# A change to a kernel

A Trainium2 kernel in Tile. Each change is traced through the code before it is run; then its result is given, and at the end why.

## The inputs

From the reference program:

~~~python
kernel_name = 'mk_macaron_d1_jaxref_r8_ac37a9'
_drawn_inputs = setup_inputs
def setup_inputs(seed: int=0):
    np.random.seed(seed)
    _w = jnp.asarray
    def _L0_attn_setup():
        import jax, jax.numpy as jnp
        import numpy as np
        D_MODEL = 128
        NUM_HEADS = 16
        D_K = D_MODEL // NUM_HEADS
        BATCH, SEQ = (2, 256)
        key = jax.random.key(seed)
        k = jax.random.split(key, 5)
        std = np.sqrt(2.0 / (D_MODEL + D_MODEL)).astype(np.float32)
        return {'x': jax.random.normal(k[0], (BATCH, SEQ, D_MODEL), dtype=jnp.float32), 'WQ': jax.random.normal(k[1], (D_MODEL, D_MODEL), dtype=jnp.float32) * std, 'WK': jax.random.normal(k[2], (D_MODEL, D_MODEL), dtype=jnp.float32) * std, 'WV': jax.random.normal(k[3], (D_MODEL, D_MODEL), dtype=jnp.float32) * std, 'WO': jax.random.normal(k[4], (D_MODEL, D_MODEL), dtype=jnp.float32) * std}
    _L0_attn_in = _L0_attn_setup()
    def _L0_ffn_setup():
        import jax, jax.numpy as jnp
        import numpy as np
        B, T, D, H, E, TOPK = (2, 256, 128, 256, 8, 2)
        key = jax.random.key(seed)
        ks = jax.random.split(key, 5)
        s_in = 1.0 / np.sqrt(D)
        s_hid = 1.0 / np.sqrt(H)
        return {'x': jax.random.normal(ks[0], (B, T, D), dtype=jnp.float32), 'gate_w': jax.random.normal(ks[1], (E, D), dtype=jnp.float32) * s_in, 'w1': jax.random.normal(ks[2], (E, H, D), dtype=jnp.float32) * s_in, 'w2': jax.random.normal(ks[3], (E, D, H), dtype=jnp.float32) * s_hid, 'w3': jax.random.normal(ks[4], (E, H, D), dtype=jnp.float32) * s_in}
    _L0_ffn_in = _L0_ffn_setup()
    _d = {'L0_attn_x': _L0_attn_in['x'], 'L0_attn_WQ': _L0_attn_in['WQ'], 'L0_attn_WK': _L0_attn_in['WK'], 'L0_attn_WV': _L0_attn_in['WV'], 'L0_attn_WO': _L0_attn_in['WO'], 'L0_ffn_gate_w': _L0_ffn_in['gate_w'], 'L0_ffn_w1': _L0_ffn_in['w1'], 'L0_ffn_w2': _L0_ffn_in['w2'], 'L0_ffn_w3': _L0_ffn_in['w3']}
    _x0 = _d['L0_attn_x']
    _d['L0_attn_x'] = jax.random.normal(jax.random.fold_in(jax.random.key(seed), 1), (16, 256, 128), dtype=_x0.dtype)
    del _x0
    return _d
def setup_inputs(seed=0):
    import zlib
    import numpy as np
    out = dict(_drawn_inputs(seed))
    spreads = {}
    factors = {}
    for name, (base, spread) in spreads.items():
        noise = np.random.default_rng([zlib.crc32(name.encode()), seed]).standard_normal(out[name].shape)
        drawn = base * np.exp(spread * noise) if base else spread * noise
        out[name] = jnp.asarray(drawn.astype(out[name].dtype))
    for name, factor in factors.items():
        out[name] = (out[name] * factor).astype(out[name].dtype)
    return out
~~~

## The kernel

This version passes the check below.

~~~python
import itertools
from contextlib import ExitStack
import concourse.bass as bass
import concourse.tile as tile
from concourse import mybir
from concourse.bass import ts
from concourse.masks import make_identity
from concourse._compat import with_exitstack
FP = mybir.dt.float32
BF = mybir.dt.bfloat16
I32 = mybir.dt.int32
AF = mybir.ActivationFunctionType
ALU = mybir.AluOpType
AX = mybir.AxisListType
PSUM = bass.MemoryType.PSUM
P = 128
NB, SEQ, D = 16, 256, 128
NH, DK = 16, 8
NE, NHID = 8, 256
NHC = NHID // P
NG = NH // 4
SET = (0, 0, 0, 1)
AT = (0, DK + 1, 2 * (DK + 1), 0)
BLK = 512
NBLK = NB * SEQ // BLK
TPB = BLK // P
NT = NB * SEQ // P
EPS = 1e-5
NHALF = 2
HBLK = NBLK // NHALF
HT = NT // NHALF
JG = 3
NJG = 13
NJ = JG * NJG
MASKED = -1e30
@with_exitstack
def macaron_kernel(
    ctx: ExitStack,
    tc: tile.TileContext,
    x: bass.AP,
    wq: bass.AP,
    wk: bass.AP,
    wv: bass.AP,
    wo: bass.AP,
    gate_w: bass.AP,
    w1: bass.AP,
    w3: bass.AP,
    w2: bass.AP,
    out: bass.AP,
):
    nc = tc.nc
    const = ctx.enter_context(tc.tile_pool(name="const", bufs=1))
    xpool = ctx.enter_context(tc.tile_pool(name="xpool", bufs=1))
    tpool = ctx.enter_context(tc.tile_pool(name="tpool", bufs=2))
    work = ctx.enter_context(tc.tile_pool(name="work", bufs=2))
    small = ctx.enter_context(tc.tile_pool(name="small", bufs=3))
    xs = []
    for t in range(NBLK):
        xs.append(xpool.tile([P, TPB, D], FP, tag=f"x{t}", name=f"x{t}"))
    def load_x(h):
        for t in range(h * HBLK, (h + 1) * HBLK):
            nc.sync.dma_start(
                out=xs[t], in_=x[ts(t, BLK), :].rearrange("(c p) d -> p c d", p=P)
            )
    sorted_x = [tc.dram_tile([NJ * P, D], FP, name=f"sorted_x{h}") for h in range(NHALF)]
    sorted_y = [tc.dram_tile([NJ * P, D], FP, name=f"sorted_y{h}") for h in range(NHALF)]
    zeros = const.tile([P, NJG * D], FP)
    nc.vector.memset(zeros, 0.0)
    def clear(h):
        rows = sorted_x[h].rearrange("(p c) d -> p (c d)", p=P)
        for n in range(JG):
            nc.sync.dma_start(out=rows[:, ts(n, NJG * D)], in_=zeros)
    gw_sb = const.tile([D, NE], FP)
    nc.scalar.dma_start(out=gw_sb, in_=gate_w)
    load_x(0)
    clear(0)
    load_x(1)
    w13_sb = const.tile([D, NE, 2, NHID], FP)
    w2_sb = const.tile([P, NHC, NE, D], FP)
    w13_f = w13_sb.rearrange("d e w h -> d (e w h)")
    w2_f = w2_sb.rearrange("p c e d -> p (c e d)")
    for n, w in enumerate((w1, w3)):
        nc.sync.dma_start(out=w13_sb[:, :, n, :], in_=w.rearrange("d (e h) -> d e h", h=NHID))
    nc.sync.dma_start(out=w2_sb, in_=w2)
    clear(1)
    wq_in = const.tile([D, NG, 4, 32], FP)
    wk_in = const.tile([D, NG, 4, 32], FP)
    wv_sb = const.tile([D, D], FP)
    wo_sb = const.tile([D, D], FP)
    nc.sync.dma_start(out=wq_in.rearrange("d g i c -> d (g i c)"), in_=wq)
    nc.sync.dma_start(out=wk_in.rearrange("d g i c -> d (g i c)"), in_=wk)
    nc.sync.dma_start(out=wv_sb, in_=wv)
    nc.sync.dma_start(out=wo_sb, in_=wo)
    ident = const.tile([P, P], FP)
    make_identity(nc, ident)
    ident_b = const.tile([P, P], BF)
    nc.vector.tensor_copy(ident_b, ident)
    mask_f = const.tile([P, P], FP)
    nc.gpsimd.memset(mask_f, 0.0)
    nc.gpsimd.affine_select(
        out=mask_f,
        in_=mask_f,
        compare_op=ALU.is_ge,
        fill=MASKED,
        base=0,
        pattern=[[-1, P]],
        channel_multiplier=1,
    )
    mask_two = const.tile([P, 2, P], BF)
    for i in range(2):
        nc.vector.tensor_copy(mask_two[:, i, :], mask_f)
    mask_qk = mask_two.rearrange("p i c -> p (i c)")
    rows4 = ident.rearrange("p (i c) -> p i c", c=32)
    own4 = const.tile([P, 4], FP)
    k_bias = const.tile([P, 2], FP)
    nc.vector.tensor_reduce(own4, rows4[:, :, DK : 3 * (DK + 1) : DK + 1], AX.X, ALU.add)
    nc.vector.tensor_reduce(k_bias[:, 0:1], own4, AX.X, ALU.add, negate=True)
    nc.vector.tensor_reduce(k_bias[:, 1:2], ident[:, DK::32], AX.X, ALU.add, negate=True)
    q_own = const.tile([P, NG], FP)
    for j in range(NG):
        nc.vector.tensor_reduce(own4, rows4[:, :, AT[j] : AT[j] + DK], AX.X, ALU.add)
        nc.vector.tensor_reduce(q_own[:, j : j + 1], own4, AX.X, ALU.add)
    neg_half = const.tile([P, TPB], FP)
    nc.gpsimd.memset(neg_half, -0.5)
    rank = const.tile([P, HT, NE], FP)
    for e in range(NE):
        nc.gpsimd.memset(rank[:, :, e], float(NE - e))
    ones_b = const.tile([P, P], BF)
    nc.vector.memset(ones_b, 1.0)
    before_f = const.tile([P, P], FP)
    nc.gpsimd.memset(before_f, 1.0)
    nc.gpsimd.affine_select(
        out=before_f,
        in_=before_f,
        compare_op=ALU.is_gt,
        fill=0.0,
        base=0,
        pattern=[[1, P]],
        channel_multiplier=-1,
    )
    before_b = const.tile([P, P], BF)
    nc.vector.tensor_copy(before_b, before_f)
    zero8 = const.tile([P, NE], FP)
    nc.vector.memset(zero8, 0.0)
    scans = []
    for i in range(2):
        sc = const.tile([P, NE + HT, NE], FP, tag=f"scan{i}", name=f"scan{i}")
        nc.vector.memset(sc, 0.0)
        scans.append(sc)
    jgrid_i = const.tile([1, NJG * 4, NE], I32)
    nc.gpsimd.iota(
        jgrid_i, pattern=[[JG, NJG], [1, 4], [0, NE]], base=0, channel_multiplier=0
    )
    jgrid = const.tile([1, NJG * 4, NE], FP)
    nc.vector.tensor_copy(jgrid, jgrid_i)
    logits = const.tile([P, NT, NE], FP)
    def moments(t):
        return finished(moments_in_steps(t))
    def finished(steps):
        while True:
            try:
                next(steps)
            except StopIteration as e:
                return e.value
    def moments_in_steps(t):
        xt = xs[t]
        st = small.tile([P, TPB, 6], FP, tag="bnst", name="st")
        mv = small.tile([P, TPB, 2], FP, tag="bnmv", name="mv")
        for c in range(TPB):
            if c == TPB // 2:
                yield
            nc.vector.bn_stats(st[:, c, :], xt[:, c, :])
            nc.vector.bn_aggr(mv[:, c, :], st[:, c, :])
        ve = small.tile([P, TPB], FP, tag="ve", name="ve")
        nc.vector.tensor_scalar(ve, mv[:, :, 1], EPS, None, ALU.add)
        rstd = small.tile([P, TPB], FP, tag="rstd", name="rstd")
        nc.gpsimd.tensor_tensor(rstd, ve, neg_half, ALU.pow)
        return mv, rstd
    def normed_by(t, mv, rstd):
        xn = xpool.tile([P, TPB, D], FP, tag=f"xn{t}", name=f"xn{t}")
        for c in range(TPB):
            nc.vector.tensor_scalar(
                xn[:, c, :],
                xs[t][:, c, :],
                mv[:, c, 0:1],
                rstd[:, c : c + 1],
                ALU.subtract,
                ALU.mult,
            )
        return xn
    def norm_in_steps(t):
        mv, rstd = yield from moments_in_steps(t)
        yield
        return normed_by(t, mv, rstd)
    def transposed(t, xn, ps):
        pt = ps.tile([P, BLK], FP, tag="misc", name="pt")
        for c in range(TPB):
            nc.tensor.transpose(pt[:, ts(c, P)], xn[:, c, :], ident)
        xnT = tpool.tile([D, BLK], FP, tag=f"xnT{t % 2}", name=f"xnT{t}")
        nc.scalar.copy(xnT, pt)
        return xnT
    def gate_logits(t, xnT, ps):
        pl = ps.tile([P, TPB, NE], FP, tag="misc", name="pl")
        for c in range(TPB):
            nc.tensor.matmul(
                out=pl[:, c, :], lhsT=xnT[:, ts(c, P)], rhs=gw_sb, start=True, stop=True
            )
        nc.vector.tensor_copy(logits[:, ts(t, TPB), :], pl)
    def route(h, ps):
        return finished(route_in_steps(h, ps))
    def route_in_steps(h, ps):
        full = [P, HT, NE]
        lg = logits[:, ts(h, HT), :]
        def new(name, shape=full, dt=FP, bufs=2):
            return work.tile(shape, dt, tag=f"g_{name}", name=name, bufs=bufs)
        def over(v):
            return v.unsqueeze(2).to_broadcast(full)
        def first_max(v, n):
            m = new(f"m{n}", [P, HT])
            nc.vector.tensor_reduce(m, v, AX.X, ALU.max)
            r = new(f"r{n}")
            nc.vector.tensor_tensor(r, v, over(m), ALU.is_equal)
            nc.vector.tensor_tensor(r, r, rank, ALU.mult)
            rm = new(f"rm{n}", [P, HT])
            nc.vector.tensor_reduce(rm, r, AX.X, ALU.max)
            hot = new(f"hot{n}")
            nc.vector.tensor_tensor(hot, r, over(rm), ALU.is_equal)
            return m, hot
        m1, hot1 = first_max(lg, 1)
        yield
        rest = new("rest")
        nc.vector.scalar_tensor_tensor(rest, hot1, -3.0e38, lg, ALU.mult, ALU.add)
        m2, hot2 = first_max(rest, 2)
        yield
        both = new("both", full, BF)
        nc.vector.tensor_tensor(both, hot1, hot2, ALU.add)
        bf = both.rearrange("p t e -> p (t e)")
        pc = ps.tile([P, HT, NE], FP, tag="misc", name="pc")
        nc.tensor.matmul(
            out=pc.rearrange("p t e -> p (t e)"), lhsT=ones_b, rhs=bf, start=True, stop=True
        )
        pos = ps.tile([P, HT, NE], FP, tag="misc", name="pos")
        nc.tensor.matmul(
            out=pos.rearrange("p t e -> p (t e)"), lhsT=before_b, rhs=bf, start=True, stop=True
        )
        yield
        src = scans[0]
        nc.vector.tensor_copy(src[:, NE:, :], pc)
        for n in range(4):
            dst = scans[(n + 1) % 2]
            s = 1 << n
            nc.vector.tensor_tensor(
                dst[:, NE:, :], src[:, NE:, :], src[:, NE - s : NE - s + HT, :], ALU.add
            )
            src = dst
        yield
        count = src[:, NE + HT - 1, :]
        ci = new("ci", [P, NE], I32)
        nc.vector.tensor_scalar(ci, count, float(P - 1), None, ALU.add)
        nc.vector.tensor_scalar(ci, ci, 7, None, ALU.arith_shift_right)
        nt = new("nt", [P, NE])
        nc.vector.tensor_copy(nt, ci)
        upto = new("upto", [P, NE])
        nc.vector.tensor_tensor_scan(upto, nt, zero8, 0.0, ALU.add, ALU.add)
        base = new("base", [P, NE])
        nc.vector.tensor_tensor(base, upto, nt, ALU.subtract)
        row = new("row")
        nc.vector.scalar_tensor_tensor(
            row,
            base.unsqueeze(1).to_broadcast(full),
            float(P),
            src[:, NE - 1 : NE - 1 + HT, :],
            ALU.mult,
            ALU.add,
        )
        nc.vector.tensor_tensor(row, row, pos, ALU.add)
        yield
        rows = new("rows", [P, 2, HT])
        pick = new("pick")
        for n, hot in enumerate((hot1, hot2)):
            nc.vector.tensor_tensor(pick, hot, row, ALU.mult)
            nc.vector.tensor_reduce(rows[:, n, :], pick, AX.X, ALU.add)
        rowi = new("rowi", [P, 2, HT], I32)
        nc.vector.tensor_copy(rowi, rows)
        yield
        past = new("past", [1, NJG * 4, NE])
        nc.vector.tensor_tensor(
            past, jgrid, upto[0:1, :].unsqueeze(1).to_broadcast([1, NJG * 4, NE]), ALU.is_ge
        )
        ej = new("ej", [1, NJG * 4])
        nc.vector.tensor_reduce(ej, past, AX.X, ALU.add)
        eji = new("eji", [1, NJG * 4], I32)
        nc.vector.tensor_scalar(eji, ej, float(NE - 1), None, ALU.min)
        d = new("d", [P, HT])
        nc.vector.tensor_tensor(d, m2, m1, ALU.subtract)
        ex = new("ex", [P, HT])
        nc.scalar.activation(ex, d, AF.Exp)
        den = new("den", [P, HT])
        nc.vector.tensor_scalar(den, ex, 2.0, 2.0, ALU.mult, ALU.add)
        c = new("c", [P, 2, HT])
        nc.vector.reciprocal(c[:, 0, :], den)
        nc.vector.tensor_tensor(c[:, 1, :], ex, c[:, 0, :], ALU.mult)
        return rowi, eji, c
    def scatter(h, xns, rowi):
        key = f"scatter{h}{groups[h]}"
        groups[h] += 1
        for t in range(HT):
            for n in range(2):
                i = nc.gpsimd.indirect_dma_start(
                    out=sorted_x[h],
                    out_offset=bass.IndirectOffsetOnAxis(ap=rowi[:, n, t : t + 1], axis=0),
                    in_=xns[t // TPB][:, t % TPB, :],
                    in_offset=None,
                )
                apart(i, key)
                yield
    groups = [0] * NHALF
    def apart(i, key):
        tc.declare_no_dep(i.ins, group=key, reason="rows of their own")
        tc.add_to_no_dep_group(key, i.ins)
    def experts(h, eji, ps_x, ps_h, ps_t, ps_y):
        loaded, xTs, hs, gs, gTs, es = {}, {}, {}, {}, {}, {}
        ys = {}
        def load(g):
            xg = work.tile([P, JG, D], FP, tag="xg", name="xg", bufs=3)
            nc.sync.dma_start(
                out=xg, in_=sorted_x[h][ts(g, JG * P), :].rearrange("(c p) d -> p c d", p=P)
            )
            loaded[g] = xg
        def turn(g):
            px = ps_x.tile([P, JG, P], FP, tag="x", name="px")
            xg = loaded.pop(g)
            for c in range(JG):
                nc.tensor.transpose(px[:, c, :], xg[:, c, :], ident)
            xT = work.tile([D, JG, P], FP, tag="xgT", name="xgT", bufs=2)
            nc.scalar.copy(xT, px)
            xTs[g] = xT
            _, es[g] = nc.values_load_multi_w_load_instructions(
                eji[0:1, 4 * g : 4 * g + JG],
                engines=[mybir.EngineType.PE],
                min_val=0,
                max_val=NE - 1,
                skip_runtime_bounds_check_because="the values are held within the experts",
            )
        def hidden(j):
            g, c = divmod(j, JG)
            ph = ps_h.tile([P, 2, NHID], FP, tag="h", name="ph")
            nc.tensor.matmul(
                out=ph.rearrange("p w h -> p (w h)"),
                lhsT=xTs[g][:, c, :],
                rhs=w13_f[:, bass.ds(es[g][c] * (2 * NHID), 2 * NHID)],
                start=True,
                stop=True,
            )
            gt = work.tile([P, NHID], FP, tag="gt", name="gt", bufs=4)
            nc.scalar.activation(gt, ph[:, 0, :], AF.Silu)
            gs[j] = gt
            return ph
        def gated(j, ph):
            nc.vector.tensor_tensor(gs[j], gs[j], ph[:, 1, :], ALU.mult)
        def flip(j):
            pt = ps_t.tile([P, NHC, P], FP, tag="t", name="pgt")
            gt = gs.pop(j)
            for hc in range(NHC):
                nc.tensor.transpose(pt[:, hc, :], gt[:, ts(hc, P)], ident)
            gT = work.tile([P, NHC, P], FP, tag="gT", name="gT", bufs=3)
            nc.vector.tensor_copy(gT, pt)
            gTs[j] = gT
            return gT
        def project(j):
            g, c = divmod(j, JG)
            if c == 0:
                ys[g] = ps_y.tile([P, JG, D], FP, tag="y", name="py")
            gT = gTs.pop(j)
            for hc in range(NHC):
                nc.tensor.matmul(
                    out=ys[g][:, c, :],
                    lhsT=gT[:, hc, :],
                    rhs=w2_f[:, bass.ds(es[g][c] * D + hc * (NE * D), D)],
                    start=(hc == 0),
                    stop=(hc == NHC - 1),
                )
            if c == JG - 1:
                yg = work.tile([P, JG, D], FP, tag="yg", name="yg", bufs=3)
                nc.scalar.copy(yg, ys.pop(g))
                nc.sync.dma_start(
                    out=sorted_y[h][ts(g, JG * P), :].rearrange("(c p) d -> p c d", p=P), in_=yg
                )
        load(0)
        load(1)
        turn(0)
        for j in range(NJ + 3):
            ph = hidden(j) if j < NJ else None
            if j < NJ and j % JG == 0:
                g = j // JG
                if g + 2 < NJG:
                    load(g + 2)
                if g + 1 < NJG:
                    turn(g + 1)
            gT = flip(j - 2) if 0 <= j - 2 < NJ else None
            if ph is not None:
                gated(j, ph)
            if 0 <= j - 3:
                project(j - 3)
            yield gT
    def combine(h, rowi, c, after_block):
        late = []
        def add():
            t, n, yt = late.pop(0)
            b, k = divmod(t, TPB)
            xt = xs[h * HBLK + b]
            nc.vector.scalar_tensor_tensor(
                xt[:, k, :], yt, c[:, n, t : t + 1], xt[:, k, :], ALU.mult, ALU.add
            )
            if k == TPB - 1 and n == 1:
                after_block(h * HBLK + b)
        for t in range(HT):
            for n in range(2):
                yt = work.tile([P, D], FP, tag="yt", name="yt", bufs=8)
                nc.gpsimd.indirect_dma_start(
                    out=yt,
                    out_offset=None,
                    in_=sorted_y[h],
                    in_offset=bass.IndirectOffsetOnAxis(ap=rowi[:, n, t : t + 1], axis=0),
                )
                late.append((t, n, yt))
                if len(late) > 4:
                    add()
                yield
        while late:
            add()
    tick = const.tile([P, 1], FP)
    def step_after(result, transfers):
        nc.gpsimd.tensor_copy(tick, result)
        next(transfers, None)
    def ffn(routes, beside, between=lambda: None):
        with (
            tc.tile_pool(name="ps_x", bufs=2, space=PSUM) as ps_x,
            tc.tile_pool(name="ps_h", bufs=2, space=PSUM) as ps_h,
            tc.tile_pool(name="ps_t", bufs=2, space=PSUM) as ps_t,
            tc.tile_pool(name="ps_y", bufs=2, space=PSUM) as ps_y,
        ):
            for h, (_, eji, _) in enumerate(routes):
                with tc.manual_schedule(
                    engines={
                        mybir.EngineType.PE,
                        mybir.EngineType.Pool,
                        mybir.EngineType.DVE,
                        mybir.EngineType.Activation,
                    }
                ):
                    for j, gT in enumerate(experts(h, eji, ps_x, ps_h, ps_t, ps_y)):
                        if gT is not None:
                            step_after(gT[:, 0, 0:1], beside[h])
                        if h == 0 and j == 4:
                            between()
                for _ in beside[h]:
                    pass
    def attention(transfers):
        with (
            tc.tile_pool(name="ps_s", bufs=1, space=PSUM) as ps_s,
            tc.tile_pool(name="ps_o", bufs=1, space=PSUM) as ps_o,
            tc.tile_pool(name="ps_m", bufs=2, space=PSUM) as ps_m,
        ):
            NP = NH // 2
            normed, ahead, xns, routes = {}, {}, [], []
            qps, kps, qms = {}, {}, {}
            moves = [transfers]
            def ready(t):
                ahead[t] = yield from norm_in_steps(t)
                yield
            def project(b):
                if b % 2 == 0:
                    normed[b // 2] = transposed(b // 2, ahead[b // 2], ps_m)
                    yield
                xT = normed[b // 2][:, ts(b % 2, SEQ)]
                va = vaugs[b % 3]
                pv = ps_m.tile([P, 2, D], FP, tag="misc", name="pv")
                for kt in range(2):
                    nc.tensor.matmul(
                        out=pv[:, kt, :], lhsT=xT[:, ts(kt, P)], rhs=wv_sb, start=True, stop=True
                    )
                va6 = va.rearrange("p k (j m i) c -> p (k j) m i c", j=2, m=2)
                pv6 = pv.rearrange("p k (j m i c) -> p (k j) m i c", j=2, m=2, i=4)
                for m in range(2):
                    nc.scalar.copy(va6[:, :, m, :, 16 * m : 16 * m + DK], pv6[:, :, m, :, :])
                yield
                qp = qps[b] = work.tile([P, NG, SEQ], FP, tag="qp", name="qp", bufs=3)
                kp = kps[b] = work.tile([P, 2, SEQ], FP, tag="kp", name="kp", bufs=3)
                for w_sb, to in zip(placed, (qp, kp)):
                    pp = ps_m.tile([P, 2, SEQ], FP, tag="misc", name="pp")
                    for i in range(2):
                        nc.tensor.matmul(
                            out=pp[:, i, :], lhsT=w_sb[:, i, :], rhs=xT, start=True, stop=True
                        )
                    if to is qp:
                        for j in range(NG):
                            nc.scalar.activation(
                                qp[:, j, :], pp[:, SET[j], :], AF.Copy, scale=q_own[:, j : j + 1]
                            )
                    else:
                        for i in range(2):
                            nc.scalar.activation(
                                kp[:, i, :], pp[:, i, :], AF.Identity, bias=k_bias[:, i : i + 1]
                            )
                    yield
            def first_scores(b, p, s):
                j, i0 = p // 2, 2 * (p % 2)
                qp, kp = qps[b], kps[b]
                for to, q, k in ((slice(0, 256), 1, slice(0, 256)), (slice(256, 384), 0, slice(0, 128))):
                    for u in range(2):
                        r = slice(32 * (i0 + u), 32 * (i0 + u) + 32)
                        nc.tensor.matmul(
                            out=s[u][:, to],
                            lhsT=qp[r, j, ts(q, P)],
                            rhs=kp[r, SET[j], k],
                            start=(q == 1),
                            stop=False,
                        )
                    yield
            def second_scores(b, p, s):
                j, i0 = p // 2, 2 * (p % 2)
                qm, kp = qms[b], kps[b]
                for to, k, q in ((slice(0, 128), 1, slice(128, 256)), (slice(128, 384), 0, slice(0, 256))):
                    for u in range(2):
                        r = slice(32 * (i0 + u), 32 * (i0 + u) + 32)
                        nc.tensor.matmul(
                            out=s[:, u, to],
                            lhsT=kp[r, SET[j], ts(k, P)],
                            rhs=qm[r, j, q],
                            start=True,
                            stop=True,
                        )
                    yield
            def maxima(b, p, s):
                j, i0 = p // 2, 2 * (p % 2)
                for u in range(2):
                    nc.tensor.matmul(
                        out=s[u][:, 128:384], lhsT=ident_b, rhs=mask_qk, start=False, stop=True
                    )
                for u in range(2):
                    nc.vector.tensor_reduce(
                        tops[b % 2][:, j, i0 + u, :],
                        s[u][:, 0:384].rearrange("p (n k) -> p n k", k=P),
                        AX.X,
                        ALU.max,
                    )
            def weights(s):
                pT = work.tile([P, 2, 384], FP, tag="pT", name="pT", bufs=5)
                nc.scalar.activation(pT, s[:, :, 0:384], AF.Exp, scale=DK**-0.5)
                for u in range(2):
                    nc.gpsimd.affine_select(
                        out=pT[:, u, 0:256].rearrange("p (n q) -> p n q", q=P),
                        in_=pT[:, u, 0:256].rearrange("p (n q) -> p n q", q=P),
                        compare_op=ALU.is_ge,
                        fill=0.0,
                        base=0,
                        pattern=[[0, 2], [1, P]],
                        channel_multiplier=-1,
                    )
                next(moves[0], None)
                return pT
            def scores(b, p):
                s2 = ps_s.tile([P, 2, 512], FP, tag="w", name="sw") if b >= 0 else None
                s1 = None
                if b + 1 < NB:
                    s1 = [ps_s.tile([P, 512], FP, tag="m", name="sm", bufs=3) for _ in range(2)]
                one = first_scores(b + 1, p ^ 1, s1) if s1 is not None else iter(())
                two = second_scores(b, p, s2) if s2 is not None else iter(())
                for _ in range(2):
                    next(one, None)
                    next(two, None)
                if s1 is not None:
                    maxima(b + 1, p ^ 1, s1)
                return weights(s2) if s2 is not None else None
            def gather_tops(b, jj):
                m, top = mpads[b % 2], tops[b % 2]
                for jx in (2 * jj, 2 * jj + 1):
                    at = AT[jx] + DK
                    nc.vector.tensor_tensor(
                        m[:, 1, jx, :, at], top[:, jx, :, 0], top[:, jx, :, 1], ALU.max
                    )
                    nc.vector.tensor_copy(m[:, 0, jx, :, at], top[:, jx, :, 2])
            def fold(b, jj):
                m = mpads[b % 2]
                if jj == 0:
                    qms[b] = work.tile([P, NG, SEQ], FP, tag="qm", name="qm")
                pm = ps_m.tile([P, 2, SEQ], FP, tag="misc", name="pm")
                for i in range(2):
                    for q in range(2):
                        nc.tensor.transpose(
                            pm[:, i, ts(q, P)],
                            m[:, q, 2 * jj + i, :, :].rearrange("p i c -> p (i c)"),
                            ident,
                        )
                nc.vector.tensor_tensor(
                    qms[b][:, ts(jj, 2), :], qps[b][:, ts(jj, 2), :], pm, ALU.add
                )
            def values(b, j, pTs, o):
                va = vaugs[b % 3]
                for kt, at, q in ((0, slice(128, 384), slice(0, 256)), (1, slice(0, 128), slice(128, 256))):
                    for i in range(4):
                        nc.tensor.matmul(
                            out=o[32 * i : 32 * i + 32, j // 2, q],
                            lhsT=va[:, kt, 4 * j + i, :],
                            rhs=pTs[i // 2][:, i % 2, at],
                            start=(j % 2 == 0 and kt == 0),
                            stop=(j % 2 == 1 and kt == 1),
                        )
            def finish(b, o):
                oT = work.tile([P, 2, SEQ], FP, tag="oT", name="oT")
                nc.scalar.copy(oT, o)
                yield
                pq = ps_m.tile([P, 2, 2, P], FP, tag="misc", name="pq")
                for q in range(2):
                    for jj in range(2):
                        nc.tensor.transpose(pq[:, q, jj, :], oT[:, jj, ts(q, P)], ident)
                heads = pq.rearrange("p q j (i m c) -> p (q j) i m c", i=4, m=2)
                rc = small.tile([P, 4, 4, 2], FP, tag="rc", name="rc")
                nc.vector.reciprocal(rc, heads[:, :, :, :, DK])
                on = work.tile([P, 2, D], FP, tag="on", name="on")
                on6 = on.rearrange("p q (j m i c) -> p (q j) m i c", j=2, m=2, i=4)
                for m in range(2):
                    nc.vector.tensor_tensor(
                        on6[:, :, m, :, :],
                        heads[:, :, :, m, 0:DK],
                        rc[:, :, :, m].unsqueeze(3).to_broadcast([P, 4, 4, DK]),
                        ALU.mult,
                    )
                yield
                pt = ps_m.tile([D, SEQ], FP, tag="misc", name="pt_o")
                for q in range(2):
                    nc.tensor.transpose(pt[:, ts(q, P)], on[:, q, :], ident)
                onT = work.tile([D, SEQ], FP, tag="onT", name="onT")
                nc.scalar.copy(onT, pt)
                yield
                po = ps_m.tile([P, 2, D], FP, tag="misc", name="po")
                for q in range(2):
                    nc.tensor.matmul(
                        out=po[:, q, :], lhsT=onT[:, ts(q, P)], rhs=wo_sb, start=True, stop=True
                    )
                xb = xs[b // 2][:, ts(b % 2, 2), :]
                nc.vector.tensor_tensor(xb, xb, po, ALU.add)
                if b % 2:
                    t = b // 2
                    yield
                    xn = yield from norm_in_steps(t)
                    yield
                    xnT = transposed(t, xn, ps_m)
                    yield
                    gate_logits(t, xnT, ps_m)
                    xns.append(xn)
                    if t % HBLK == HBLK - 1:
                        yield
                        h = t // HBLK
                        routes.append((yield from route_in_steps(h, ps_m)))
                        moves[0] = itertools.chain(
                            moves[0], scatter(h, xns[h * HBLK :], routes[h][0])
                        )
            finished(ready(0))
            for b in range(2):
                finished(project(b))
            finished(ready(1))
            for p in range(NP):
                scores(-1, p)
            gather_tops(0, 0)
            fold(0, 0)
            before, late, last = None, iter(()), None
            for b in range(NB):
                coming = project(b + 2) if b + 2 < NB else iter(())
                if b % 2 and b + 3 < NB:
                    coming = itertools.chain(coming, ready((b + 3) // 2))
                o = None
                pTs = []
                for p in range(NP):
                    pTs.append(scores(b, p))
                    if p == 0 and last is not None:
                        values(b - 1, NG - 1, *last)
                        ending = finish(b - 1, last[1])
                        next(ending)
                        late = itertools.chain(late, ending)
                    next(coming, None)
                    if p == 0:
                        gather_tops(b, 1)
                    if p == 1:
                        fold(b, 1)
                    if p == 4 and b + 1 < NB:
                        gather_tops(b + 1, 0)
                    if p == 5 and b + 1 < NB:
                        fold(b + 1, 0)
                    next(late, None)
                    if p and p % 2 == 0:
                        if o is None:
                            o = ps_o.tile([P, 2, SEQ], FP, tag="o", name="o")
                        values(b, p // 2 - 1, pTs[p - 2 : p], o)
                for _ in coming:
                    pass
                last = (pTs[NP - 2 :], o)
            values(NB - 1, NG - 1, *last)
            late = itertools.chain(late, finish(NB - 1, last[1]))
            for _ in late:
                pass
            return routes, moves[0]
    routes, moves = [], []
    with (
        tc.tile_pool(name="ps_first", bufs=4, space=PSUM) as ps,
        tc.manual_schedule(
            engines={
                mybir.EngineType.PE,
                mybir.EngineType.DVE,
                mybir.EngineType.Activation,
            }
        ),
    ):
        for h in range(NHALF):
            blocks = range(h * HBLK, (h + 1) * HBLK)
            xns, xnTs = [], []
            at = moments(blocks[0])
            for t in blocks:
                following = moments(t + 1) if t + 1 in blocks else None
                xns.append(normed_by(t, *at))
                xnTs.append(transposed(t, xns[-1], ps))
                if t > blocks[0]:
                    gate_logits(t - 1, xnTs[-2], ps)
                at = following
                if h == 1:
                    for _ in range(2 * HT // HBLK):
                        next(moves[0], None)
            gate_logits(blocks[-1], xnTs[-1], ps)
            routes.append(route(h, ps))
            moves.append(scatter(h, xns, routes[h][0]))
    placed, mpads, tops, vaugs = [], [], [], []
    def prepare():
        for w_in in (wq_in, wk_in):
            w_sb = const.tile([D, 2, 4, 32], FP, tag=f"w_placed{len(placed)}", name="w_placed")
            nc.gpsimd.memset(w_sb, 0.0)
            for j in range(NG):
                nc.gpsimd.tensor_copy(
                    w_sb[:, SET[j], :, AT[j] : AT[j] + DK], w_in[:, j, :, 0:DK]
                )
            placed.append(w_sb.rearrange("d s i c -> d s (i c)"))
        for i in range(2):
            mp = const.tile([P, 2, NG, 4, 32], FP, tag=f"mpad{i}", name=f"mpad{i}")
            nc.gpsimd.memset(mp, 0.0)
            mpads.append(mp)
            tops.append(const.tile([P, NG, 4, 3], FP, tag=f"top{i}", name=f"top{i}"))
        for i in range(3):
            va = const.tile([P, 2, NH, 32], FP, tag=f"vaug{i}", name=f"vaug{i}")
            nc.gpsimd.memset(va, 0.0)
            va6 = va.rearrange("p k (j m i) c -> p (k j) m i c", j=2, m=2)
            for m in range(2):
                nc.gpsimd.memset(va6[:, :, m, :, 16 * m + DK], 1.0)
            vaugs.append(va)
    def back(h, routes, after_block):
        return combine(h, routes[h][0], routes[h][2], after_block)
    def store(t):
        nc.sync.dma_start(
            out=out[ts(t, BLK), :].rearrange("(c p) d -> p c d", p=P), in_=xs[t]
        )
    none = lambda t: None
    ffn(routes, (moves[1], back(0, routes, none)), prepare)
    with tc.manual_schedule(
        engines={
            mybir.EngineType.PE,
            mybir.EngineType.Pool,
            mybir.EngineType.DVE,
            mybir.EngineType.Activation,
        }
    ):
        routes, left = attention(back(1, routes, none))
    ffn(routes, (left, back(0, routes, store)))
    for _ in back(1, routes, store):
        pass
def kernel(**inputs):
    import numpy as np
    import concourse.bacc as bacc
    from concourse.bass_utils import run_bass_kernel_spmd
    def given(name):
        return np.asarray(inputs[f"L0_{name}"])
    def heads(w):
        padded = np.zeros((D, NH, 32), w.dtype)
        padded[:, :, :DK] = w.reshape(D, NH, DK)
        return padded.reshape(D, NH * 32)
    laid = {
        "x": given("attn_x").reshape(NB * SEQ, D),
        "wq": heads(given("attn_WQ")),
        "wk": heads(given("attn_WK")),
        "wv": given("attn_WV"),
        "wo": given("attn_WO"),
        "gate_w": given("ffn_gate_w").T,
        "w1": given("ffn_w1").transpose(2, 0, 1).reshape(D, NE * NHID),
        "w3": given("ffn_w3").transpose(2, 0, 1).reshape(D, NE * NHID),
        "w2": given("ffn_w2").transpose(2, 0, 1).reshape(NHC, P, NE, D).transpose(1, 0, 2, 3),
    }
    nc = bacc.Bacc("TRN2", target_bir_lowering=False, num_devices=1)
    arrays, args = {}, []
    for name, a in laid.items():
        a = np.ascontiguousarray(a)
        arrays[f"in_{name}"] = a
        args.append(
            nc.dram_tensor(f"in_{name}", a.shape, mybir.dt.from_np(a.dtype), kind="ExternalInput").ap()
        )
    args.append(nc.dram_tensor("out_y", (NB * SEQ, D), FP, kind="ExternalOutput").ap())
    with tile.TileContext(nc) as tc:
        macaron_kernel(tc, *args)
    r = run_bass_kernel_spmd(nc, [arrays], core_ids=[0])
    return r.results[0]["out_y"].reshape(NB, SEQ, D)
~~~

## The check

Each version is built for the chip and then run in the instruction-level simulator with its race detector on. The run must end, and the outputs must be finite and agree with the reference within bounds. A version can fail by a data race, a semaphore race, a deadlock, NaN or inf, wrong values, a read of memory that it has not written, or a refusal by the build. The simulator fills memory that was never written with NaN and refuses most reads of bytes that still belong to an earlier tile. Tile gives a tile its slot at its first write; tiles of one tag take their slots in the order in which the code first writes them, while other ready work may be reordered; a deadlock over slots is found when the kernel is built.

## Change 1, to the kernel above

~~~diff
--- before.py
+++ after.py
@@ -177,8 +177,12 @@
         nc.gpsimd.tensor_tensor(rstd, ve, neg_half, ALU.pow)
         return mv, rstd
     def normed_by(t, mv, rstd):
+        return finished(normed_in_steps(t, mv, rstd))
+    def normed_in_steps(t, mv, rstd):
         xn = xpool.tile([P, TPB, D], FP, tag=f"xn{t}", name=f"xn{t}")
         for c in range(TPB):
+            if c == TPB // 2:
+                yield
             nc.vector.tensor_scalar(
                 xn[:, c, :],
                 xs[t][:, c, :],
@@ -191,7 +195,7 @@
     def norm_in_steps(t):
         mv, rstd = yield from moments_in_steps(t)
         yield
-        return normed_by(t, mv, rstd)
+        return (yield from normed_in_steps(t, mv, rstd))
     def transposed(t, xn, ps):
         pt = ps.tile([P, BLK], FP, tag="misc", name="pt")
         for c in range(TPB):
@@ -433,6 +437,10 @@
     def step_after(result, transfers):
         nc.gpsimd.tensor_copy(tick, result)
         next(transfers, None)
+    def every_other(transfers):
+        for _ in transfers:
+            yield
+            yield
     def ffn(routes, beside, between=lambda: None):
         with (
             tc.tile_pool(name="ps_x", bufs=2, space=PSUM) as ps_x,
@@ -465,7 +473,8 @@
             NP = NH // 2
             normed, ahead, xns, routes = {}, {}, [], []
             qps, kps, qms = {}, {}, {}
-            moves = [transfers]
+            moves = [every_other(transfers)]
+            routing = [False]
             def ready(t):
                 ahead[t] = yield from norm_in_steps(t)
                 yield
@@ -474,6 +483,20 @@
                     normed[b // 2] = transposed(b // 2, ahead[b // 2], ps_m)
                     yield
                 xT = normed[b // 2][:, ts(b % 2, SEQ)]
+                qp = qps[b] = work.tile([P, NG, SEQ], FP, tag="qp", name="qp", bufs=3)
+                kp = kps[b] = work.tile([P, 2, SEQ], FP, tag="kp", name="kp", bufs=3)
+                def columns(w_sb, i, pp):
+                    nc.tensor.matmul(out=pp, lhsT=w_sb[:, i, :], rhs=xT, start=True, stop=True)
+                def queries(i):
+                    pp = ps_m.tile([P, SEQ], FP, tag="misc", name="ppq")
+                    columns(placed[0], i, pp)
+                    for j in range(NG):
+                        if SET[j] == i:
+                            nc.scalar.activation(
+                                qp[:, j, :], pp, AF.Copy, scale=q_own[:, j : j + 1]
+                            )
+                queries(0)
+                yield
                 va = vaugs[b % 3]
                 pv = ps_m.tile([P, 2, D], FP, tag="misc", name="pv")
                 for kt in range(2):
@@ -485,25 +508,15 @@
                 for m in range(2):
                     nc.scalar.copy(va6[:, :, m, :, 16 * m : 16 * m + DK], pv6[:, :, m, :, :])
                 yield
-                qp = qps[b] = work.tile([P, NG, SEQ], FP, tag="qp", name="qp", bufs=3)
-                kp = kps[b] = work.tile([P, 2, SEQ], FP, tag="kp", name="kp", bufs=3)
-                for w_sb, to in zip(placed, (qp, kp)):
-                    pp = ps_m.tile([P, 2, SEQ], FP, tag="misc", name="pp")
-                    for i in range(2):
-                        nc.tensor.matmul(
-                            out=pp[:, i, :], lhsT=w_sb[:, i, :], rhs=xT, start=True, stop=True
-                        )
-                    if to is qp:
-                        for j in range(NG):
-                            nc.scalar.activation(
-                                qp[:, j, :], pp[:, SET[j], :], AF.Copy, scale=q_own[:, j : j + 1]
-                            )
-                    else:
-                        for i in range(2):
-                            nc.scalar.activation(
-                                kp[:, i, :], pp[:, i, :], AF.Identity, bias=k_bias[:, i : i + 1]
-                            )
-                    yield
+                queries(1)
+                pp = ps_m.tile([P, 2, SEQ], FP, tag="misc", name="ppk")
+                for i in range(2):
+                    columns(placed[1], i, pp[:, i, :])
+                for i in range(2):
+                    nc.scalar.activation(
+                        kp[:, i, :], pp[:, i, :], AF.Identity, bias=k_bias[:, i : i + 1]
+                    )
+                yield
             def first_scores(b, p, s):
                 j, i0 = p // 2, 2 * (p % 2)
                 qp, kp = qps[b], kps[b]
@@ -558,7 +571,6 @@
                         pattern=[[0, 2], [1, P]],
                         channel_multiplier=-1,
                     )
-                next(moves[0], None)
                 return pT
             def scores(b, p):
                 s2 = ps_s.tile([P, 2, 512], FP, tag="w", name="sw") if b >= 0 else None
@@ -575,12 +587,15 @@
                 return weights(s2) if s2 is not None else None
             def gather_tops(b, jj):
                 m, top = mpads[b % 2], tops[b % 2]
-                for jx in (2 * jj, 2 * jj + 1):
-                    at = AT[jx] + DK
-                    nc.vector.tensor_tensor(
-                        m[:, 1, jx, :, at], top[:, jx, :, 0], top[:, jx, :, 1], ALU.max
-                    )
-                    nc.vector.tensor_copy(m[:, 0, jx, :, at], top[:, jx, :, 2])
+                first = 2 * jj * P + AT[2 * jj] + DK
+                apart_by = P + AT[2 * jj + 1] - AT[2 * jj]
+                flat = m.rearrange("p q j i c -> p q (j i c)")
+                def cols(q):
+                    both = flat[:, q, first : first + 2 * apart_by]
+                    return both.rearrange("p (j c) -> p j c", c=apart_by)[:, :, 0:97:32]
+                g = slice(2 * jj, 2 * jj + 2)
+                nc.vector.tensor_tensor(cols(1), top[:, g, :, 0], top[:, g, :, 1], ALU.max)
+                nc.vector.tensor_copy(cols(0), top[:, g, :, 2])
             def fold(b, jj):
                 m = mpads[b % 2]
                 if jj == 0:
@@ -651,54 +666,67 @@
                     gate_logits(t, xnT, ps_m)
                     xns.append(xn)
                     if t % HBLK == HBLK - 1:
+                        routing[0] = True
                         yield
                         h = t // HBLK
                         routes.append((yield from route_in_steps(h, ps_m)))
+                        routing[0] = False
                         moves[0] = itertools.chain(
                             moves[0], scatter(h, xns[h * HBLK :], routes[h][0])
                         )
             finished(ready(0))
             for b in range(2):
                 finished(project(b))
-            finished(ready(1))
+            coming_block = ready(1)
+            for _ in range(2):
+                next(coming_block)
             for p in range(NP):
                 scores(-1, p)
             gather_tops(0, 0)
             fold(0, 0)
-            before, late, last = None, iter(()), None
+            PROJECT = ((3, 5, 6, 7), (1, 3, 7))
+            BLOCK = ((0, 1), (3, 7))
+            ENDED = ((2, 3, 4, 6, 7), (2, 3, 4))
+            OLDER = ((), (0, 1, 5, 6))
+            ended, older, last = iter(()), iter(()), None
             for b in range(NB):
+                odd = b % 2
                 coming = project(b + 2) if b + 2 < NB else iter(())
-                if b % 2 and b + 3 < NB:
-                    coming = itertools.chain(coming, ready((b + 3) // 2))
+                if odd and b + 3 < NB:
+                    coming_block = ready((b + 3) // 2)
                 o = None
                 pTs = []
                 for p in range(NP):
                     pTs.append(scores(b, p))
-                    if p == 0 and last is not None:
-                        values(b - 1, NG - 1, *last)
-                        ending = finish(b - 1, last[1])
-                        next(ending)
-                        late = itertools.chain(late, ending)
-                    next(coming, None)
+                    next(moves[0], None)
                     if p == 0:
                         gather_tops(b, 1)
+                        if last is not None:
+                            values(b - 1, NG - 1, *last)
+                            older = itertools.chain(older, ended)
+                            ended = finish(b - 1, last[1])
+                            next(ended)
                     if p == 1:
                         fold(b, 1)
                     if p == 4 and b + 1 < NB:
                         gather_tops(b + 1, 0)
                     if p == 5 and b + 1 < NB:
                         fold(b + 1, 0)
-                    next(late, None)
+                    if p in ENDED[odd]:
+                        next(ended, None)
+                    if p in OLDER[odd] or routing[0]:
+                        next(older, None)
+                    if p in PROJECT[odd]:
+                        next(coming, None)
+                    if p in BLOCK[odd]:
+                        next(coming_block, None)
                     if p and p % 2 == 0:
                         if o is None:
                             o = ps_o.tile([P, 2, SEQ], FP, tag="o", name="o")
                         values(b, p // 2 - 1, pTs[p - 2 : p], o)
-                for _ in coming:
-                    pass
                 last = (pTs[NP - 2 :], o)
             values(NB - 1, NG - 1, *last)
-            late = itertools.chain(late, finish(NB - 1, last[1]))
-            for _ in late:
+            for _ in itertools.chain(older, ended, finish(NB - 1, last[1])):
                 pass
             return routes, moves[0]
     routes, moves = [], []
~~~

### Trace

1. The diff, hunk by hunk.
- `normed_by` becomes a wrapper over `normed_in_steps`, which yields at `c == 2`. `norm_in_steps` uses it. It touches `xn{t}`.
- `every_other` is added, and `moves = [every_other(transfers)]` halves the rate of the half-1 combine. `routing` is a new flag.
- `project(b)`: `queries(0)` into a `[P, SEQ]` `misc` tile, then `pv`, then `queries(1)` together with the keys. Tags `qp`, `kp`, `misc`.
- `next(moves[0], None)` moves from `weights` to after `scores`.
- `gather_tops`: one strided write per query half for two groups of `mpads`.
- `finish` sets and clears `routing[0]`.
- The main loop uses the tables PROJECT, BLOCK, ENDED, OLDER, and splits `late` into `ended` and `older`. It touches every `misc` PSUM tile in `ps_m` (`bufs=2`).

2. `gather_tops` addresses. A flat index is j*128 + i*32 + c.
- jj=0: `first` = 0+0+8 = 8, `apart_by` = 128+9 = 137, second group 145 = 128+9+8. The slice ends at 282.
- jj=1: `first` = 256+18+8 = 282, `apart_by` = 128-18 = 110, second group 392 = 384+0+8. The slice ends at 502, within 512.
- `0:97:32` gives 0, 32, 64, 96, so the shape is [P,2,4], equal to `top[:, g, :, 0]`. The same bytes as before are written; this closes.

3. Is `project(b)` complete before `first_scores(b, ...)`? In an even iteration the table (3,5,6,7) gives transpose, `queries(0)`, `pv`, then `queries(1)` with keys. In an odd one (1,3,7) gives the last three. All land in iteration b-2, and the scores of b start in iteration b-1. `SET` = (0,0,0,1), so `queries(0)` writes j=0,1,2 and `queries(1)` writes j=3; `qp` is whole. `qp`/`kp` with three slots reuse those of b-1. `fold(b-1, 1)` and `second_scores(b-1, ...)` are already issued. `vaugs[(b+2)%3]` is rewritten at p=6 or p=3, after `values(b-1, NG-1, ...)` at p=0. Closed.

4. Is `ahead[t]` set in time? `ready` needs four `next` calls: half the statistics, the rest with `pow`, half of `xn`, then the rest and the assignment. `ready(1)` gets two before the loop and two at b=0, p=0 and 1; `project(2)` reads `ahead[1]` at p=3. `ready(2)` gets b=1 p=3,7 and b=2 p=0,1, and `project(4)` starts at b=2 p=3. The last, `ready(7)`, spans b=11 and b=12. Closed.

5. Does the slower combine still update `xs[4..7]` before they are normalised? Step k of `combine` falls on call 2k-1, and step k adds item k-4. Block 4 is complete at step 12, call 23, which is b=2 p=6; `ready(4)` starts at b=5. Block 5: call 39, b=4, read from b=7. Block 6: call 55, b=6, read from b=9. Block 7: step 33, call 65, b=8 p=0, read from b=11. Closed by `ready((b + 3) // 2)`.

6. `finish` of an odd b, call by call: 1 `oT`; 2 `pq`, `rc`, `on`; 3 `pt_o`, `onT`; 4 `po` and the residual; 5 and 6 statistics; 7 and 8 `xn`; 9 `transposed`; 10 `gate_logits` and, for t=3 or 7, `routing[0] = True`; 11 `first_max(lg, 1)`; 12 second maximum; 13 `both` and the matmuls into `pc` and `pos`; 14 `tensor_copy(src[:, NE:, :], pc)` and the scan; 15 `tensor_tensor(row, row, pos, ALU.add)`; 16 `rowi`; 17 the rest.
For t=3 this is `finish(7)`. Iteration 8: p=0 call 1, then ENDED[0] = (2,3,4,6,7) gives calls 2 to 6. Iteration 9: `older` takes it over at p=0, and OLDER[1] = (0,1,5,6) gives calls 7, 8, 9, 10. `routing[0]` is then true, so p=7 gives call 11. Iteration 10: p=0 call 12, p=1 call 13, p=2 call 14, p=3 call 15.
`finish(6)` used its four calls in iteration 7, so nothing in the chain delays `finish(7)`.

7. Who else wants a `misc` slot while `pc` and `pos` are live? Both are first written by call 13 at b=10, p=1, and occupy both slots of `ps_m`. The next reader of either is call 14. At b=10, p=2 the loop runs:
`if p in ENDED[odd]: next(ended, None)` and only after it `if p in OLDER[odd] or routing[0]: next(older, None)`.
`odd` is 0 and 2 is in ENDED[0]. `ended` is `finish(9)`, which had call 1 at p=0, so this is its call 2: `pq = ps_m.tile(...)`, four PE transposes, then `nc.vector.reciprocal(rc, heads...)`. It comes before the read of `pc`.

8. Can the scheduler escape by moving the read of `pc` up? Attention runs inside `tc.manual_schedule` with PE, Pool, DVE and Activation listed, so these engines keep the written order. PE: the transposes into `pq` need a slot, freed at the earliest by the copy of `pc`. DVE: that copy stands behind `reciprocal(rc, ...)` and the `on` multiplies, which read `pq`. So PE waits for DVE's copy and DVE's reciprocal waits for PE's transposes. `pos` is freed only at call 15, later still. That is a closed cycle over slots.

9. Does the old order meet the same thing? There `finish(7)` made `pc` and `pos` at b=9, p=2 in `late`. At p=3 `coming` was already in `ready`, which uses no PSUM, and `late` was one serial chain, so no other `finish` ran before the copy. At p=4 `pos` was read, and `fold` came at p=5. The split into `ended` and `older` removes exactly that protection.

10. Remaining places. Scatter of half 0 is available from b=10 p=6, with 42 calls for 32 transfers, enough before the second `ffn`. `oT`, `on`, `onT` and the `small` tiles never have more live than slots. `o` is copied at p=0 and rewritten at p=2. These close.

11. Weighing: addresses, values and the combine order hold. The only fault is the third `misc` tile demanded at b=10, p=2, with both slots held by `pc` and `pos` whose readers come later in DVE's fixed order. It does not depend on timing, and a slot deadlock is found during the build. The forecast is a deadlock.

Verdict before the run: it deadlocks (chance of passing: 4 in 100).

### Result

The version deadlocked.

~~~text
DeadlockException: Deadlock detected!
Tile pq_5586 (needed by I-5587, InstMatmult from kernel.py::632) is waiting for a slot of tag 'misc' of pool 'ps_m' (bufs=2); all of that tag's slots are held by pc_5561, pos_5563.
If the tiles on a line above must be live at the same time, raise bufs= for their tag or give some of them another tag.
  line 832, in kernel: with tile.TileContext(nc) as tc:
~~~

## Trying a fix

Step 7 found it: at b=10, p=2, `pq_5586` asks for a `misc` slot while `pc_5561` and `pos_5563` hold both. The repair advances `older` before `ended`, so that the copy of `pc` frees a slot first.

~~~diff
--- before.py
+++ after.py
@@ -713,8 +713,8 @@
                     if p == 5 and b + 1 < NB:
                         fold(b + 1, 0)
+                    if p in OLDER[odd] or routing[0]:
+                        next(older, None)
                     if p in ENDED[odd]:
                         next(ended, None)
-                    if p in OLDER[odd] or routing[0]:
-                        next(older, None)
                     if p in PROJECT[odd]:
                         next(coming, None)
~~~

Call 13 at p=1 follows `fold(10, 1)`. At p=2, call 14 reads `pc` before `pq` is written, and `pq` needs only that one slot. At p=3, call 15 reads `pos` before `pt_o` and `project(12)`. Every other `misc` tile is written and read within one step, and the second routing is drained serially. The call counts stay unchanged. The remaining risk is an unrelated fault that the build stop hid, which the trace makes unlikely. Chance of passing: 91 in 100.

The patched version passed the check.

The run confirms that advancing `older` first lets the kernel build and agree with the reference; the patched version was not run on a chip. The patch cures the fault. The two swapped `if`s both advance their list in one trip only at b=10, p=2, 3 and 4, so it reorders only those, and p=2 is the trip that deadlocked. It gives up no part of the change. `pos` still holds one slot until p=3, and no other place needs mending.

## Why change 1 failed

The rule comes from the message: a tile waits while its tag's slots are all held. That DVE cannot take the freeing read ahead of the blocked one comes from the code, where `tc.manual_schedule` lists the engine. Before the change one serial `late` chain ran the copy of `pc` at b=9, p=3, before any other `misc` tile was asked for.

On a chip. The build stops while the instructions are being ordered, so no program exists and nothing reaches a chip.

The trace in hindsight. Step 7 decided it, with step 6's call count and step 8's fixed DVE order. Step 9's older order recounts too: `pc` and `pos` at call 12, b=9, p=2, with the copy next at p=3. The patched version retains the addresses, tables and halved combine rate that steps 2 to 5 closed, so its pass supports those closings.

To carry over. When a change splits one serial chain of generator steps into several that take turns under a manual schedule, list the tiles, in PSUM or SBUF, that each generator holds across a yield. Compare them with the tag's `bufs` at every trip where another generator asks for that tag before the reader is issued.
